# A change to a kernel

A Trainium2 kernel in raw Bass. Each change is traced through the code before it is run; then its result is given, and at the end why.

## The inputs

From the reference program:

~~~python
kernel_name = 'mk_decoder_postln_d2_seqx_r8_4c7071'
~~~

The reference program's inputs, by name, type and shape:

~~~text
x: float32 [8, 256, 128]
ctx_1024: float32 [8, 512, 128]
mask_BxS2_ff1: float32 [8, 512]
L0_attn_w_qkv: float32 [384, 128]
L0_attn_w_proj: float32 [128, 128]
L0_attn_b_proj: float32 [128]
L0_attn_rel_bias: float32 [257, 16]
L0_xattn_cos: float32 [512, 32]
L0_xattn_sin: float32 [512, 32]
L0_xattn_ln_lat_g: float32 [128]
L0_xattn_ln_lat_b: float32 [128]
L0_xattn_ln_ctx_g: float32 [128]
L0_xattn_ln_ctx_b: float32 [128]
L0_xattn_Wq: float32 [128, 1024]
L0_xattn_Wkv: float32 [128, 2048]
L0_xattn_Wo: float32 [1024, 128]
L0_xattn_bo: float32 [128]
L0_ffn_weight: float32 [128, 128]
L0_ffn_ln_gamma: float32 [128]
L0_ffn_ln_beta: float32 [128]
L1_attn_Wi: float32 [128, 128]
L1_attn_bi: float32 [128]
L1_attn_Ws: float32 [128, 128]
L1_attn_bs: float32 [128]
L1_attn_Wo: float32 [128, 128]
L1_attn_bo: float32 [128]
L1_attn_A: float32 [128, 128]
L1_attn_B: float32 [128, 128]
L1_attn_C: float32 [128, 128]
L1_xattn_wq: float32 [128, 128]
L1_xattn_wk: float32 [128, 128]
L1_xattn_wv: float32 [128, 128]
L1_xattn_ln_gamma: float32 [128]
L1_xattn_ln_beta: float32 [128]
L1_xattn_dense_w: float32 [128, 128]
L1_xattn_dense_b: float32 [128]
L1_ffn_weight: float32 [128, 128]
L1_ffn_bias: float32 [128]
~~~

## The kernel

This version passes the check below. Parts that the changes do not touch are left out, as marked.

~~~python
from collections import namedtuple
from contextlib import ExitStack
import numpy as np
import concourse.bass as bass
from concourse import mybir
F32 = mybir.dt.float32
F32R = mybir.dt.float32r
BF16 = mybir.dt.bfloat16
U32 = mybir.dt.uint32
ALU = mybir.AluOpType
ACT = mybir.ActivationFunctionType
AX_X = mybir.AxisListType.X
B, T, D = 8, 256, 128
S = 512
P = 128
QT = T // P
KB = S // P
NT = B * QT
H = 16
# ... lines 20 to 23 left out
DH = 64
HALF = DH // 2
PAIRS = H // 2
INNER = H * DH
# ... lines 28 to 61 left out
    if job in (D_Q, D_V):
        return 0
    return job
# ... lines 65 to 83 stand in the diff
    def add(key, kind, target, second, fixed=None):
        nonlocal bank
        bank = fixed or (second if second and bank == "p" else "p")
        engine = "dve" if kind[:4] == "keys" else "act"
        done[engine] += 1
        jobs[key] = Job(len(jobs) + 1, bank, last_of_bank.get(bank), (engine, done[engine]), target)
# ... lines 90 to 96 stand in the diff
    first = dict(done)
    for b in range(B):
        for p in range(PAIRS):
            for kind, target in prep_targets(p, b == B - 1).items():
                add((b, p, kind), kind, target, SECOND_BANK[p] if b < B - 1 else "o0")
    return jobs, queries_done, keys_done, done, first
JOB, QUERIES_DONE, KEYS_DONE, ALL_JOBS, FIRST_DONE = number_jobs()
def last_o0_job(b):
    return [j.done for key, j in JOB.items() if len(key) == 3 and key[0] == b and key[1] < 3 and j.bank == "o0"][-1]
LAST_D2_JOB = [j.done for j in JOB.values() if j.bank == "d2"][-1]
# ... lines 107 to 109 left out
Z_FIRST = 512
# ... lines 111 to 121 left out
def n(b, per, k):
    return b * per + k
class Chain:
    def __init__(self, eng, sem):
        self.eng, self.sem, self.k = eng, sem, 0
# ... lines 127 to 132 left out
def decoder(nc, a, out):
    with ExitStack() as ctx:
        def sb(name, shape, dt=F32):
            return ctx.enter_context(nc.sbuf_tensor(name, shape, dt))
        def sem(name):
            return ctx.enter_context(nc.semaphore(name))
# ... lines 139 to 145 left out
        prep_bank = {"p": bank_p, "o0": o0_bank, "d2": bank_d2, "s0": sc[:, 0, :], "s1": sc[:, 1, :], "o": ob}
# ... lines 147 to 155 left out
        w_qkv_t = sb("w_qkv_t", [P, 3 * D])
        w_proj_t = sb("w_proj_t", [P, D])
# ... lines 158 to 164 stand in the diff
        sin_t = sb("sin_t", [P, S])
        w_l1kv = sb("w_l1kv", [P, 2 * D])
# ... lines 167 to 195 left out
        ctx_t = sb("ctx_t", [P, S])
        cn = sb("cn", [P, KB, D])
        cn_raw = ctx_t
        cn_s = sb("cn_s", [P, 2, 2, S], F32R)
# ... lines 200 to 209 left out
        y = sb("y", [P, QT, D])
        lat = sb("lat", [P, QT, D])
# ... lines 212 to 217 stand in the diff
        qh = sb("qh", [P, 2, T])
        v = sb("v", [P, 2, KB, 2 * P])
# ... lines 220 to 225 left out
        mats = km[:, :, :].rearrange("p j t -> p (j t)").rearrange("p (k d) -> p k d", d=D)
        M_WI, M_WS, M_WO, M_A, M_B, M_C, M_FFN0, M_FFN1 = range(8)
# ... lines 228 to 238 left out
        kvm = mats[:, B:2 * B, :]
# ... lines 240 to 247 left out
        one_row = sin_t[0:1, :]
# ... lines 249 to 267 left out
        mats_in = sem("mats_in")
# ... lines 269 to 344 left out
        sin_kept = sem("sin_kept")
# ... lines 346 to 362 left out
        p_full = sem("p_full")
        y_full = sem("y_full")
        y_free = sem("y_free")
        p_free = {"act": sem("p_free_by_act"), "dve": sem("p_free_by_dve")}
        weights_high = sem("weights_high")
        weights_split = sem("weights_split")
        keys_split = sem("keys_split")
# ... lines 370 to 376 left out
        exp0_done = sem("exp0_done")
        rec0_ready = sem("rec0_ready")
# ... lines 379 to 384 stand in the diff
        unit_full = sem("unit_full")
        exp_done = sem("exp_done")
# ... lines 387 to 413 left out
        wkv_nat = prob[:, 0, :, :].rearrange("p k c -> p (k c)")
        wq_nat = prob[:, 1, 0:2, :].rearrange("p k c -> p (k c)")
# ... lines 416 to 419 left out
        def _(sp):
            loads = {rel_in: 0, proj_in: 0, trig_in: 0, first_in: 0, ctx_cols_in: 0, keep_in: 0, split_in: 0, weights_in: 0}
            def load(dst, src, slow=False, signal=weights_in):
                loads[signal] += 1
                sp.dma_start(dst, src, allow_slow_non_contiguous=slow).then_inc(signal, 16)
# ... lines 425 to 429 left out
            sp.dma_start(xb[:, :, :], a["x"][0].rearrange("(k p) d -> p k d", p=P)).then_inc(x_in, 16)
            sp.dma_start(cb[:, :, :], a["ctx_1024"][0].rearrange("(k p) d -> p k d", p=P)).then_inc(ctx_in, 16)
            sp.wait_ge(d_free, 1)
            sp.dma_start(scratch, rel_row).then_inc(scratch_out, 16)
# ... lines 434 to 438 left out
            sp.wait_ge(scratch_out, 16)
            for j in range(G):
                sp.dma_start(bias_mask[:, j:H:G, :], rows(scratch, (1, P), j * SCRATCH, [(G * SCRATCH, G), (1, BAND)])
                             ).then_inc(bias_in[j], 16)
            load(keep[:, :, :], a["mask_BxS2_ff1"].rearrange("b (k p) -> p b k", p=P), slow=True, signal=keep_in)
            load(wkv_nat, a["L0_xattn_Wkv"], signal=split_in)
            load(wq_nat, a["L0_xattn_Wq"], signal=split_in)
# ... lines 446 to 461 left out
            col("L1_xattn_ln_beta", L1_B)
            row("L1_xattn_dense_b", b_dense)
# ... lines 464 to 481 stand in the diff
                            (M_FFN1, "L1_ffn_weight")):
                sp.dma_start(mats[:, k, :], a[name]).then_inc(mats_in, 16)
            x4_of_batch = x4_dram.rearrange("k (i b) d -> b k i d", b=B)
            def rows_of_x4(k):
                sp.wait_ge(x4_out, 16 * k)
                sp.dma_start(x4_rows[k - 1:P:H, :, :], x4_of_batch[:, k - 1]).then_inc(x4_rows_in, 16)
            for k in range(1, WINDOWS + 2):
                if k - 1 < WINDOWS:
                    sp.wait_ge(x4_ready, k)
                    sp.dma_start(x4_dram[k - 1], x4[:, k - 1, :]).then_inc(x4_out, 16)
                if k >= 2:
                    w = k - 2
                    sp.wait_ge(att_ready, w + 1)
                    sp.dma_start(att_dram[w], att[:, w, :]).then_inc(att_out, 16)
                    if k == WINDOWS:
                        rows_of_x4(k)
                    sp.wait_ge(att_out, 16 * (w + 1))
                    sp.wait_ge(mixed_in, 16 * w)
                    sp.dma_start(mixed[:, w, :].rearrange("p (i e) -> p i e", e=HD),
# ... lines 501 to 505 left out
            for k, part in enumerate((slice(0, 4), slice(4, 8), slice(8, 12), slice(12, 14), slice(14, 16))):
                if k < 3:
                    sp.wait_ge(out_ready, k + 1)
                else:
                    sp.wait_ge(last_ready, k - 2)
                sp.dma_start(out_rows[:, part, :], f_all[:, part, :]).then_inc(out_done, 16)
            sp.wait_ge(out_done, 16 * 5)
        @block.gpsimd
        def _(pool):
# ... lines 515 to 545 left out
            def scale_and_bias(before):
                scale, bias = act_scale[:, 0, :], act_bias[:, :]
                pool.wait_ge(var_ready, before + 1)
                link(g.tensor_tensor(var_eps[:, 4:8], mv[:, 4:8, 1], epsilons[:, 0, 4:8], ALU.add))
                link(g.tensor_tensor(scale, var_eps[:, 4:8], minus_half[:, 4:8], ALU.pow))
# ... lines 551 to 557 stand in the diff
                    pool.wait_ge(x_in, n(b, 16, 16))
                    if after:
                        pool.wait_ge(x1_ready, b)
# ... lines 561 to 564 left out
                if slot in S_KV_SCALE:
                    half = S_KV_SCALE.index(slot)
                    scale = act_scale[:, 1 + half, :]
                    if half == 0:
                        if b == 0:
                            pool.wait_ge(keep_in, 16)
                            g.tensor_tensor(kv_factor[:, :, :, 1], keep[:, :, :], keep[:, :, :], ALU.mult)
                            g.tensor_copy(keep_pair[:, :, :, 0], keep[:, :, :])
                            link(g.tensor_tensor(keep_pair[:, :, :, 1], keep[:, :, :], keep[:, :, :], ALU.mult))
# ... lines 574 to 579 left out
                    g.tensor_tensor(scale, scale,
                                    kv_factor[:, b, 2 * half:2 * half + 2, :].rearrange("p k t -> p (k t)"),
                                    ALU.mult).then_inc(kv_scale_ready, 1)
                if slot in S_AFFINE:
# ... lines 584 to 587 left out
                    row, op = (l1_g, ALU.mult) if first else (l1_b, ALU.add)
# ... lines 589 to 604 left out
            def split_low(part, low, full, high):
                pool.wait_ge(weights_high, part + 1)
                return g.tensor_tensor(low, full, high.bitcast(F32), ALU.subtract)
            pool.wait_ge(d_full, 2)
            pool.wait_ge(scratch_out, 16)
            g.memset(prob1[:, :, 0:WINDOW], 0.0).then_inc(zeros_ready, 1)
            self_attention(0, S_CTX, 0)
# ... lines 612 to 623 stand in the diff
            rotate(1)
            def rstd_of_f(b):
                rstd_of(0, b, QT, 1e-3, half=1, ready=f_var, done=f_rstd)
            def batch(b, last=False):
                for p in range(PAIRS):
                    pair = n(b, PAIRS, p)
                    def slots(lo, hi):
                        for i in range(lo, hi if not last else lo):
                            self_attention(b + 1, PER_PAIR * p + i, SELF_NORMS * (b + 1))
                    slots(0, 2)
                    pool.wait_ge(clamped, 2 * pair + 1)
                    if pair >= 2:
                        pool.wait_ge(o_full, pair - 1)
                    pp = prob[:, p % 2]
                    first = g.tensor_tensor(psum[:, p % 2, :], pp[:, 0, :], pp[:, 1, :], ALU.add)
                    if pair == B * PAIRS - 1:
# ... lines 640 to 642 left out
                    pool.wait_ge(clamped, 2 * pair + 2)
# ... lines 644 to 646 left out
                    slots(2, 5)
                    if p + 2 < PAIRS or not last:
                        rotate(pair + 2)
                    if p == 0 and b >= 1:
                        rstd_of(b - 1, 0, QT, EPS_LN, ready=y_var_ready, done=y_rstd_ready)
                    slots(5, 6)
# ... lines 653 to 658 left out
            pool.wait_ge(p_free["dve"], ALL_JOBS["dve"])
# ... lines 660 to 672 left out
            def finish_dense(k):
                pool.wait_ge(dense_normed, k + 1)
                link(g.tensor_tensor(mixed[:, k, :], mixed[:, k, :], l1_g[:, :], ALU.mult))
# ... lines 676 to 693 left out
            def affine_of(k, count=4):
# ... lines 695 to 703 left out
                g.tensor_tensor(tail_bias[:, at], tail_bias[:, at], minus_one[:, 0:count], ALU.mult).then_inc(rstd_ready, 1)
# ... lines 705 to 726 left out
        def _(act):
# ... lines 728 to 763 left out
            def self_attention(b, slot, norms):
# ... lines 765 to 794 left out
                if slot == S_CN:
                    by_feature = dict(scale=cols[:, CTX_G:CTX_G + 1], bias=cols[:, CTX_B:CTX_B + 1])
                    evacuate(b, A_CN, cn_raw[:, :], bank_a[:, :], free=False, **by_feature)
                    s.activation(cn_s[:, b % 2, 0, :], bank_a[:, :], ACT.Identity, **by_feature).then_inc(a_free, 1)
            def values(job, half):
                act.wait_ge(p_full, job.full)
                s.activation(v[:, job.target % 2, 2 * half:2 * half + 2, :],
                             prep_bank[job.bank].rearrange("p (k c) -> p k c", k=2),
                             ACT.Identity).then_inc(p_free["act"], 1)
            def queries(job):
                act.wait_ge(p_full, job.full)
                s.activation(qh[:, job.target % 2, :], prep_bank[job.bank][:, 0:T],
                             ACT.Identity).then_inc(p_free["act"], 1)
# ... lines 808 to 827 left out
            s.activation(cn_s[:, 0, 0, :], bank_p[:, :], ACT.Identity, **by_feature).then_inc(cn_kept, 1)
# ... lines 829 to 838 left out
            s.activation(sin_t[:, :], bank_d2[:, :], ACT.Identity, scale=sign[:, 0:1]).then_inc(sin_kept, 1)
# ... lines 840 to 850 left out
            def keep_turned(job, dst, src):
                act.wait_ge(ta_full, job)
                s.activation(dst, src, ACT.Identity).then_inc(ta_free, 1)
# ... lines 854 to 857 left out
            def batch(b, last=False):
                for p in range(PAIRS):
                    pair = n(b, PAIRS, p)
                    def exps(u):
                        act.wait_ge(unit_full, 2 * pair + u + 1)
                        if pair >= 2 and u == 0:
                            act.wait_ge(o_full, pair - 1)
                        s.activation(prob[:, p % 2, 2 * u:2 * u + 2, :].rearrange("p k (h q) -> p h k q", h=2),
                                     sc[:, 0:2, :].rearrange("p h (k q) -> p h k q", k=2), ACT.Exp,
                                     scale=DH ** -0.5).then_inc(exp_done, 1)
                    def slots(lo, hi):
                        for i in range(lo, hi if not last else lo):
                            self_attention(b + 1, PER_PAIR * p + i, SELF_NORMS * (b + 1))
# ... lines 871 to 921 left out
            def apply_affine(k, dst, src, count, ready):
                act.wait_ge(rstd_ready, late_norms + k + 1)
                for i in range(count):
                    at = 4 * (k % 2) + i
                    last = s.activation(dst[:, i, :], src[:, i, :], ACT.Identity, scale=rstd[:, at:at + 1],
# ... lines 927 to 966 left out
        def _(dve):
            chain = Chain(dve, dve_chain)
            link = chain.link
# ... lines 970 to 976 stand in the diff
            w.tensor_copy(rel_row[:, P - 1:P + WINDOW], bank_d[0:H, 0:WINDOW + 1]).then_inc(d_free, 1)
            dve.wait_ge(d_full, 2)
            w.tensor_copy(w_qkv_t[:, :], bank_d2[:, 0:3 * D])
            w.tensor_copy(w_proj_t[:, :], bank_d2[:, 3 * D:4 * D]).then_inc(d_free, 1)
            def prepare_trig():
                dve.wait_ge(trig_in, 16 * 2)
                for t in range(2):
                    last = w.tensor_copy(trig_rep[:, t],
                                         trig_nat[:, t].unsqueeze(2).broadcast_to([P, KB, 4, HALF]))
# ... lines 986 to 998 left out
            def keep_cos():
                dve.wait_ge(trig_full, 1)
                w.tensor_copy(cos_t[:, :], bank_d[:, :]).then_inc(cos_kept, 1)
# ... lines 1002 to 1014 left out
            def normalize(dsts, tiles, half=0):
                for i, (dst, tile) in enumerate(zip(dsts, tiles)):
                    at = 4 * half + i
                    last = w.tensor_scalar(dst, tile, mv[:, at, 0:1], rstd[:, at:at + 1], ALU.subtract, ALU.mult)
# ... lines 1019 to 1043 left out
            def self_attention(b, slot, norms):
# ... lines 1045 to 1049 left out
                if slot == S_Q:
                    bank_ready(b, D_Q)
                    w.tensor_scalar(q0[:, :], bank_d[:, 0:T], HD ** -0.5, None, ALU.mult).then_inc(d_free, 1)
                if slot == S_V:
                    bank_ready(b, D_V)
                    for t in range(QT):
                        last = w.tensor_tensor(vm[:, t],
                                               bank_d2[:, t * D:(t + 1) * D].unsqueeze(1).broadcast_to([P, G, D]),
                                               quad_mask[:, :, :], ALU.mult)
                    last.then_inc(d_free, 1)
                if slot in S_SCORE:
# ... lines 1061 to 1070 left out
                    if at % 2 == 1:
                        dve.wait_ge(d_free, n(b, DVE_JOBS, SETUP_D + D_SCORE + at + 1))
                        w.tensor_scalar(neg_max[:, :, j, :], row_max[:, :, j, :], -1.0, None,
                                        ALU.mult).then_inc(neg_ready, 1)
# ... lines 1075 to 1081 left out
                if slot == S_DIVIDE:
                    dve.wait_ge(o0_full, n(b, 1, 1))
                    dve.wait_ge(a_free, n(b, ACT_JOBS, SETUP_A + A_REC + 1) if b >= 1 else FIRST_REC)
                    w.tensor_tensor(o0[:, :], o0_bank[:, 0:T], rec_t[:, :], ALU.mult).then_inc(o0_ready, 1)
# ... lines 1086 to 1101 left out
                if slot == S_KV_SUM:
                    bank_ready(b, D_KV)
                    w.tensor_copy(kv_sums[:, b, D:D + 2], bank_d[:, D:D + 2])
                    link(w.tensor_tensor(kv_sums[:, b, 0:D], bank_d[:, 0:D], l1_g[:, :], ALU.mult))
                    w.scalar_tensor_tensor(out=kv_sums[:, b, 0:D], in0=l1_b[:, :], scalar=kv_sums[:, b, D + 1:D + 2],
                                           in1=kv_sums[:, b, 0:D], op0=ALU.mult, op1=ALU.add).then_inc(d_free, 1)
# ... lines 1108 to 1111 left out
                if slot == S_CN_LOW:
# ... lines 1113 to 1115 left out
                        dve.wait_ge(a_free, n(b, ACT_JOBS, SETUP_A + A_CN + 1))
                    raw = cn_raw if b >= 1 else cn_raw_first
# ... lines 1118 to 1131 stand in the diff
            def first_score(at):
# ... lines 1133 to 1157 stand in the diff
            dve.wait_ge(ctx_full, 1)
            w.tensor_copy(ctx_t[:, :], bank_p[:, :]).then_inc(ctx_kept, 1)
# ... lines 1160 to 1163 left out
            first_score(7)
            centre_weights()
# ... lines 1166 to 1195 stand in the diff
                bank = ob
                dve.wait_ge(o_full, pair + 1)
                if p == 0 and b >= 1:
                    dve.wait_ge(y_full, b)
                elif pair >= 1:
                    dve.wait_ge(on_ready, pair)
                link(w.reciprocal(o_rec[:, :], bank[:, T:2 * T]))
                w.tensor_tensor(on[:, p, :], bank[:, 0:T], o_rec[:, :], ALU.mult).then_inc(on_ready, 1)
            def add_output(b):
                dve.wait_ge(x1p_ready, b + 1)
                dve.wait_ge(y_full, b + 1)
# ... lines 1207 to 1217 left out
            def round8(dst, src, lev, scale):
                link(w.tensor_scalar(src, src, scale, None, ALU.mult))
                link(w.tensor_scalar(lev.bitcast(U32), src.bitcast(U32), 0x7F800000, None, ALU.bitwise_and))
                link(w.tensor_scalar(lev, lev, FP8_MIN_NORMAL, FP8_ROUND, ALU.max, ALU.mult))
                link(w.tensor_tensor(src, src, lev, ALU.add))
                return w.tensor_tensor(dst, src, lev, ALU.subtract)
# ... lines 1224 to 1235 left out
            def beside_last_batch(p):
# ... lines 1237 to 1242 left out
                if p == 1:
                    dve.wait_ge(mats_in, 16 * 8)
                    w.tensor_reduce(w_top[:, :], mats[:, M_FFN1, :], AX_X, ALU.max, apply_absolute_value=True)
                    w.tensor_reduce(cell(F_SUM), mats[:, M_FFN0, :], AX_X, ALU.add,
                                    apply_absolute_value=True).then_inc(red_ready, 1)
                if p == 3:
                    dve.wait_ge(td_full, 1)
                    w.tensor_reduce(diag2[0:1, 1:2], bank_d[0:1, P:2 * P], AX_X, ALU.max)
                    w.tensor_scalar(cell(BETA), bank_d[:, 0:1], 1.0 / (D * D), None, ALU.mult).then_inc(td_free, 1)
# ... lines 1252 to 1254 left out
                    link(w.tensor_scalar(w_round, mats[:, M_FFN0, :], cell(INV_BETA), ROUND, ALU.mult, ALU.add))
# ... lines 1256 to 1262 left out
                if p == 6:
                    hm = head_mask[:, :].unsqueeze(1).unsqueeze(3).broadcast_to([P, B, H, HD])
                    w.tensor_tensor(kvm.rearrange("p b (h d) -> p b h d", d=HD),
                                    kv_sums[:, 0:B, 0:D].rearrange("p b (h d) -> p b h d", d=HD), hm,
                                    ALU.mult).then_inc(kvm_ready, 1)
# ... lines 1268 to 1273 left out
            def quantize_weights():
                dve.wait_ge(td_free, 3)
                link(w.reciprocal(cell(Q_SCALE + 1), cell(Q_SCALE + 1)))
                link(w.tensor_scalar(cell(Q_SCALE + 1), cell(Q_SCALE + 1), FP8_MAX, None, ALU.mult))
                round8(w8[:, 0, :], mats[:, M_FFN1, :], w8_level, cell(Q_SCALE + 1)).then_inc(w_top_ready, 1)
            def batch(b, last=False):
                for p in range(PAIRS):
                    pair = n(b, PAIRS, p)
                    def clamp(hf):
                        dve.wait_ge(exp_done, 2 * pair + hf + 1)
# ... lines 1284 to 1286 left out
                    def add_last_sums():
                        dve.wait_ge(last_sum_begun, 1)
                        dve.wait_ge(clamped, 2 * pair + 2)
                        link(w.tensor_tensor(psum[:, p % 2, :], psum[:, p % 2, :], prob[:, p % 2, 2, :], ALU.add))
                        w.tensor_tensor(psum[:, p % 2, :], psum[:, p % 2, :], prob[:, p % 2, 3, :],
                                        ALU.add).then_inc(last_sum_ready, 1)
                    def slots(lo, hi):
# ... lines 1294 to 1303 stand in the diff
                        attended(pair - 1)
# ... lines 1305 to 1314 stand in the diff
                    if p == 0 and b >= 1:
                        normalize_output(b - 1)
# ... lines 1317 to 1324 left out
            dve.wait_ge(y_full, B)
# ... lines 1326 to 1345 left out
            w.tensor_scalar(cell(F_SCALE), cell(F_ALL), cell(BETA), 1.0 / QB, ALU.mult, ALU.mult)
            link(w.reciprocal(cell(F_INV), cell(F_ALL)))
            def quantize_f(k):
                part = f_by_half[:, k // 2, 4 * (k % 2):4 * (k % 2) + 4, :]
                link(w.tensor_scalar(part, part, QB, cell(F_INV), ALU.mult, ALU.mult))
                limit = float(np.float32(QB - 1e-5))
                w.tensor_scalar(part, part, -limit, limit, ALU.max, ALU.min).then_inc(f_quantized, 1)
            pre3 = (t4, k_cos[:, :].rearrange("p (t d) -> p t d", d=D))
            def add_product(k):
# ... lines 1355 to 1361 left out
                w.scalar_tensor_tensor(out=pre3[k % 2], in0=bank[:, :].rearrange("p (t d) -> p t d", d=D),
                                       scalar=cell(F_SCALE), in1=x2_by_half[:, half, part, :], op0=ALU.mult,
# ... lines 1364 to 1391 left out
            def rectify_queries(k):
# ... lines 1393 to 1399 left out
                w.tensor_tensor(k_weighed.rearrange("p (i b) -> p i b", b=B), q1_t.rearrange("p (i b) -> p i b", b=B),
                                key_sums, ALU.mult).then_inc(q1_ready, 1)
            def divide_attended(k):
# ... lines 1403 to 1405 left out
                w.tensor_tensor(att[:, k, :].rearrange("p (h e) -> p h e", e=HD),
                                ob[:, 0:P].rearrange("p (h e) -> p h e", e=HD),
                                den[:, :].unsqueeze(2).broadcast_to([P, H, HD]), ALU.mult).then_inc(att_ready, 1)
# ... lines 1409 to 1499 left out
            w.tensor_scalar(cell(Q_SCALE), cell(Q_SCALE), FP8_MAX, None, ALU.mult).then_inc(q_scale_ready, 1)
# ... lines 1501 to 1503 left out
            w.tensor_scalar(cell(Q_INV), cell(Q_INV), -SHIFT, None, ALU.mult).then_inc(td_free, 1)
            def quantize(k):
                part = slice(4 * k, 4 * k + 4)
                lev, low = level[:, part, :], scaled_down[:, part, :]
# ... lines 1508 to 1515 left out
            def add_last(k):
# ... lines 1517 to 1522 left out
                w.scalar_tensor_tensor(out=res, in0=bank_d[:, :].rearrange("p (t d) -> p t d", d=D),
                                       scalar=cell(Q_INV), in1=res, op0=ALU.mult, op1=ALU.add).then_inc(td_free, 1)
# ... lines 1525 to 1553 left out
        def _(pe):
# ... lines 1555 to 1557 left out
            def split_mm(out_ap, a_high, a_low, b_high, b_low, **kw):
                mm(out_ap, a_high, b_low, start=True, stop=False, **kw)
                mm(out_ap, a_low, b_high, start=False, stop=False, **kw)
                return mm(out_ap, a_high, b_high, start=False, stop=True, **kw)
# ... lines 1562 to 1573 left out
            def turn_probs(at, bank):
                for i, (qt, j, kt, g) in enumerate(jobs[at]):
                    h = 4 * g + j
                    src = prob0[:, h, :] if qt == 0 else prob1[:, h, kt * P:(kt + 1) * P]
# ... lines 1578 to 1591 left out
            def self_attention(b, slot):
# ... lines 1593 to 1597 left out
                def weigh_values(t):
                    a_job(A_TURN + t + 1)
                    if t == 0 and b >= 1:
                        engine, count = last_o0_job(b - 1)
                        pe.wait_ge(p_free[engine], count)
# ... lines 1603 to 1621 left out
                if slot == S_V:
                    bank = d_job(D_V)
                    if b == 1:
                        for engine in FIRST_DONE:
                            pe.wait_ge(p_free[engine], FIRST_DONE[engine])
# ... lines 1627 to 1686 left out
            def prep_of(job):
                if job.before is not None:
# ... lines 1689 to 1699 stand in the diff
                c = slice(job.target * 2 * P, (job.target + 1) * 2 * P)
                for k in range(2):
                    kb = slice((2 * half + k) * P, (2 * half + k + 1) * P)
                    last = split_mm(bank[:, k * 2 * P:(k + 1) * 2 * P], cn_s[:, b % 2, 0, kb], cn_s[:, b % 2, 1, kb],
                                    wv_s[:, 0, c], wv_s[:, 1, c], skip_group_check=True)
                last.then_inc(p_full, 1)
            def prep_queries(job, b):
                bank = prep_of(job)
                c = slice(job.target * P, (job.target + 1) * P)
                split_mm(bank[:, 0:T], wq_s[:, 0, c], wq_s[:, 1, c], lat_s[:, b % 2, 0, :],
                         lat_s[:, b % 2, 1, :]).then_inc(p_full, 1)
# ... lines 1711 to 1793 left out
            last.then_inc(a_full, 1)
            first_weigh(TURNS - 1).then_inc(o0_full, 1)
# ... lines 1796 to 1806 stand in the diff
            self_attention(0, S_KV_SUM)
            prep_values(JOB["values 1", 0], 0, 1)
            pe.wait_ge(weights_in, 16 * SETUP_LOADS)
            pe.wait_ge(lat_ready, 1)
            for qt in range(QT):
# ... lines 1812 to 1819 stand in the diff
                pe.wait_ge(on_ready, n(b, PAIRS, PAIRS))
                for p in range(PAIRS):
# ... lines 1822 to 1824 left out
                product.then_inc(y_full, 1)
            def values_of(pair):
                b, q = divmod(pair, PAIRS)
# ... lines 1828 to 1830 left out
                elif pair >= 1:
                    pe.wait_ge(on_ready, pair)
                for kb in range(KB):
                    if kb % 2 == 0:
                        pe.wait_ge(clamped, 2 * pair + kb // 2 + 1)
                    for h in range(2):
                        lo = P * (q % 2) + DH * h
                        mm(o[DH * h:DH * (h + 1), 0:T], v[:, (q // 2) % 2, kb, lo:lo + DH],
                           prob[:, q % 2, kb, T * h:T * (h + 1)], start=(kb == 0), stop=(kb == KB - 1),
                           skip_group_check=True)
            def sum_of(pair):
                q = pair % PAIRS
                if pair + 1 < B * PAIRS:
                    pe.wait_ge(psum_ready, pair + 1)
                else:
                    pe.wait_ge(last_sum_ready, 1)
                for h in range(2):
                    last = mm(ob[DH * h:DH * (h + 1), T:2 * T], ones[:, 0:DH],
# ... lines 1849 to 1868 left out
            def beside_last_batch(p):
                if p == 2:
                    engine, count = LAST_D2_JOB
                    pe.wait_ge(p_free[engine], count)
                if p >= 2:
                    output_of_last(p - 2)
                if p == 1:
                    pe.wait_ge(a_free, SETUP_A + B * ACT_JOBS)
                    pe.wait_ge(mats_in, 16 * 8)
                    for k, m in enumerate((M_A, M_B, M_WO)):
                        last = turn(bank_a[:, k * P:(k + 1) * P], mats[:, m, :])
# ... lines 1880 to 1888 left out
                if p == 4:
                    pe.wait_ge(td_free, 1)
                    mm(bank_d[:, 0:D], mats[:, M_WI, :], b_t, start=True, stop=True, skip_group_check=True)
                    mm(bank_d[:, D:2 * D], mats[:, M_WS, :], a_t, start=True, stop=True, skip_group_check=True)
                    mm(bank_d[:, 2 * D:3 * D], mats[:, M_C, :], wo_t, start=True, stop=True, skip_group_check=True)
                    mm(bank_d[0:1, 3 * D:4 * D], cols[:, BI_COL:BI_COL + 1], b_t, start=True, stop=True,
                       skip_group_check=True).then_inc(td_full, 1)
                if p == 6:
                    pe.wait_ge(td_free, 2)
                    mm(bank_d[:, 0:D], mats[:, M_WS, :], g_t, start=True, stop=True, skip_group_check=True)
# ... lines 1899 to 1905 left out
            def batch(b, last=False):
                for p in range(PAIRS):
                    pair = n(b, PAIRS, p)
                    def unit(u):
                        if u == 0:
                            pe.wait_ge(kr_ready, pair + 1)
                            pe.wait_ge(p_free["act"], QUERIES_DONE[pair])
                        if 2 * pair + u >= 1:
                            pe.wait_ge(exp_done, 2 * pair + u)
                        for k in range(2):
                            kb = 2 * u + k
                            for h in range(2):
                                rows_of = slice(DH * h, DH * (h + 1))
# ... lines 1919 to 1921 left out
                    def slots(lo, hi):
                        for i in range(lo, hi if not last else lo):
                            self_attention(b + 1, PER_PAIR * p + i)
                    def prep(kind, make, *args):
# ... lines 1926 to 1933 stand in the diff
                        if p == PAIRS - 2 and not last:
                            pe.wait_ge(o0_ready, b + 2)
                        if p == 4 and not last:
# ... lines 1937 to 1943 stand in the diff
                        sum_of(pair - 1)
                    slots(1, 2)
                    unit(1)
# ... lines 1947 to 1953 stand in the diff
                        prep("values 1", prep_values, 1)
                        slots(5, 6)
                    else:
                        prep("values 0", prep_values, 0)
                        slots(2, 4)
# ... lines 1959 to 1965 stand in the diff
                        beside_last_batch(p)
            for b in range(0, B - 1):
# ... lines 1968 to 1973 left out
            output_of_last(PAIRS - 1).then_inc(y_full, 1)
            for engine in ALL_JOBS:
                pe.wait_ge(p_free[engine], ALL_JOBS[engine])
# ... lines 1977 to 2011 left out
            def z_third(part, third):
                lo = Z_FIRST + P * part
                for half in range(0, P, HALF_ROWS):
                    of = slice(half, half + HALF_ROWS)
                    bank = cf[of, lo:lo + P]
                    if third == 0:
                        mm(bank, bwi_t[:, of], x3_t[:, lo:lo + P], start=(lo % 512 == 0), stop=False,
                           skip_group_check=True)
                    elif third == 1:
                        mm(bank, aws_t[:, of], x3_t[:, lo - B:lo + P - B], start=False, stop=False,
# ... lines 2022 to 2024 left out
            def step(t):
                pe.wait_ge(h_ready, t)
                for lo in range(0, P, HALF_ROWS):
                    last = mm(cf[lo:lo + HALF_ROWS, t * B:(t + 1) * B], a_t[:, lo:lo + HALF_ROWS],
# ... lines 2029 to 2191 left out
def kernel(**inputs):
# ... lines 2193 to 2198 left out
    for name in _INS:
        arr = _np.ascontiguousarray(inputs[name])
        arrays[f"in_{name}_dram"] = arr
        args[name] = nc.dram_tensor(f"in_{name}_dram", arr.shape, _mybir.dt.from_np(arr.dtype),
                                    kind="ExternalInput").ap()
# ... lines 2204 to 2207 left out
~~~

## The check

Each version is built for the chip and then run in the instruction-level simulator with its race detector on. The run must end, and the outputs must be finite and agree with the reference within bounds. A version can fail by a data race, a semaphore race, a deadlock, NaN or inf, wrong values, a read of memory that it has not written, or a refusal by the build. The simulator fills memory that was never written with NaN and refuses most reads of bytes that still belong to an earlier tile. The race detector takes semaphore waits and drains, with what follows from them, as order. Queue order serves between TensorE's matmuls and transposes, except in the row-tile case below; on another engine it does not order a compute instruction's write after an earlier compute instruction's read, whatever the distance. It also counts as data races, when nothing orders them, two engines on one PSUM bank and 32-partition quadrant, reads included; two matmuls from different row tiles of one tiling mode into one bank and quadrant; and two Pool instructions in which different Q7 cores both read or both write the same 16 partitions, the cores being counted from each operand's start partition. A wait on an engine's compute instruction covers its earlier compute instructions. Most reads of SBUF or PSUM bytes last written under another tensor's name are refused, padding included.

## Change 1, to the kernel above

~~~diff
--- before.py
+++ after.py
@@ -65,19 +65,17 @@
 def prep_targets(p, last):
     target = {}
     if p == PAIRS - 1:
-        return {} if last else {"keys a": 1, "values 0": 0, "values 1": 0, "queries": 0, "keys b": 1}
+        return {} if last else {"keys": 1, "values 0": 0, "values 1": 0, "queries": 0}
     if p + 2 < PAIRS or not last:
-        target["keys a"] = (p + 2) % PAIRS
+        target["keys"] = (p + 2) % PAIRS
     target["queries"] = p + 1
-    if p + 2 < PAIRS or not last:
-        target["keys b"] = (p + 2) % PAIRS
     if p % 2 == 1:
         target["values 0"] = target["values 1"] = (p + 1) // 2
     return target
 Job = namedtuple("Job", "full bank before done target")
-FIRST_JOBS = {("keys a", 0): 0, ("keys b", 0): 0, ("values 0", 0): 0, ("values 1", 0): 0, ("keys a", 1): 1,
-              ("keys b", 1): 1, ("queries", 0): 0}
-FIRST_BANKS = ("p", "d2", "s0", "s1", "o", "p", "s0")
+FIRST_JOBS = {("keys", 0): 0, ("values 0", 0): 0, ("values 1", 0): 0, ("keys", 1): 1, ("queries", 0): 0}
+FIRST_BANKS = ("p", "s0", "s1", "o", "s0")
+SWAPS = 4 * 16
 SECOND_BANK = ("o0", "o0", "o0", None, "d2", "d2", "o0", "o0")
 def number_jobs():
     jobs, queries_done, keys_done, done, bank, last_of_bank = {}, [], [], {"act": 0, "dve": 0}, None, {}
@@ -90,7 +88,7 @@
         last_of_bank[bank] = jobs[key].done
         if kind == "queries":
             queries_done.append(done[engine])
-        if kind == "keys b":
+        if kind == "keys":
             keys_done.append(done[engine])
     for ((kind, k), target), first_bank in zip(FIRST_JOBS.items(), FIRST_BANKS):
         add((kind, k), kind, target, None, first_bank)
@@ -158,7 +156,6 @@
         wq_s = sb("wq_s", [P, 2, INNER], F32R)
         wk_s = sb("wk_s", [P, 2, INNER], F32R)
         wv_s = sb("wv_s", [P, 2, INNER], F32R)
-        wkx_s = sb("wkx_s", [P, 2, INNER], F32R)
         sign = sb("sign", [P, 1])
         wo = sb("wo", [P, PAIRS, D])
         cos_t = sb("cos_t", [P, S])
@@ -212,6 +209,7 @@
         lat_raw = x_t
         lat_s = sb("lat_s", [P, 2, 2, T], F32R)
         k_cos = sb("k_cos", [P, S])
+        k_raw = sb("k_raw", [P, S])
         k_sin = sb("k_sin", [P, S])
         cn_raw_first = k_sin
         kr = sb("kr", [P, 2, S])
@@ -379,6 +377,7 @@
         o0_full = sem("o0_full")
         o0_ready = sem("o0_ready")
         lat_ready = sem("lat_ready")
+        k_swapped = sem("k_swapped")
         kr_ready = sem("kr_ready")
         y_var_ready = sem("y_var_ready")
         y_rstd_ready = sem("y_rstd_ready")
@@ -464,18 +463,36 @@
             row("L1_ffn_bias", b_ffn)
             assert loads == {rel_in: 1, proj_in: 1, trig_in: 2, first_in: FIRST_LOADS, ctx_cols_in: 2, keep_in: 1, split_in: 2,
                              weights_in: SETUP_LOADS}, loads
-            def load_next(b, src):
+            def load_x(b, src):
                 sp.wait_ge(a_free, n(b, ACT_JOBS, SETUP_A + A_X + 1) if b >= 1 else FIRST_X)
                 sp.wait_ge(xbp_ready, n(b, 1, 1))
                 sp.dma_start(xb[:, :, :], a["x"][src].rearrange("(k p) d -> p k d", p=P)).then_inc(x_in, 16)
+            def load_ctx(b, src):
                 if b == 0:
                     sp.wait_ge(ctx_kept, 1)
                 else:
                     sp.wait_ge(a_free, n(b, ACT_JOBS, SETUP_A + A_CTX + 1))
                 sp.wait_ge(cn_ready, n(b, 1, 1))
                 sp.dma_start(cb[:, :, :], a["ctx_1024"][src].rearrange("(k p) d -> p k d", p=P)).then_inc(ctx_in, 16)
-            for b in range(1, B):
-                load_next(b - 1, b)
+            def swap_halves(key):
+                sp.wait_ge(p_free["dve"], KEYS_DONE[key])
+                if key >= 1:
+                    sp.wait_ge(kr_ready, key)
+                for lo in range(0, P, HALF):
+                    other = lo + HALF if lo % DH == 0 else lo - HALF
+                    sp.dma_start(k_sin[lo:lo + HALF, :], k_raw[other:other + HALF, :]).then_inc(k_swapped, 16)
+            load_x(0, 1)
+            load_ctx(0, 1)
+            swap_halves(0)
+            swap_halves(1)
+            for b in range(B):
+                for p in range(PAIRS):
+                    if p == 1 and b + 2 < B:
+                        load_x(b + 1, b + 2)
+                    if p == 4 and b + 2 < B:
+                        load_ctx(b + 1, b + 2)
+                    if p + 2 < PAIRS or b + 1 < B:
+                        swap_halves(n(b, PAIRS, p) + 2)
             sp.wait_ge(y_full, B - 1)
             for k, name in ((M_WI, "L1_attn_Wi"), (M_WS, "L1_attn_Ws"), (M_WO, "L1_attn_Wo"), (M_A, "L1_attn_A"),
                             (M_B, "L1_attn_B"), (M_C, "L1_attn_C"), (M_FFN0, "L0_ffn_weight"),
@@ -551,7 +568,7 @@
                 link(g.tensor_tensor(bias, mv[:, 4:8, 0], scale, ALU.mult))
                 g.tensor_tensor(bias, bias, minus_one[:, :], ALU.mult).then_inc(rstd_ready, 1)
             def rotate(key):
-                pool.wait_ge(p_free["dve"], KEYS_DONE[key])
+                pool.wait_ge(k_swapped, SWAPS * (key + 1))
                 g.tensor_tensor(kr[:, key % 2, :], k_cos[:, :], k_sin[:, :], ALU.add).then_inc(kr_ready, 1)
             def self_attention(b, slot, norms, after=True):
                 if slot == S_X:
@@ -612,12 +629,7 @@
             pool.wait_ge(proj_in, 16)
             self_attention(0, S_X, 0, after=False)
             self_attention(0, S_KV_SCALE[0], 0)
-            swapped = "c (h t d) -> c t h d"
-            split_low(0, wk_s[:, 1, :], wkv_nat[:, 0:INNER], wk_s[:, 0, :])
-            for t in range(2):
-                high, low = (wkx_s[:, k, :].rearrange(swapped, t=2, d=HALF)[:, t] for k in range(2))
-                last = split_low(1, low, wkv_nat[:, 0:INNER].rearrange(swapped, t=2, d=HALF)[:, 1 - t], high)
-            last.then_inc(keys_split, 1)
+            split_low(0, wk_s[:, 1, :], wkv_nat[:, 0:INNER], wk_s[:, 0, :]).then_inc(keys_split, 1)
             self_attention(0, S_KV_SCALE[1], 0)
             for slot in (*S_AFFINE, S_PROJ, S_X1):
                 self_attention(0, slot, 0)
@@ -970,7 +982,7 @@
             w = nc.vector
             for block_row in range(4):
                 lo = HALF * block_row
-                w.memset(sign[lo:lo + HALF, :], 1.0 if block_row % 2 == 1 else -1.0)
+                w.memset(sign[lo:lo + HALF, :], -1.0 if block_row % 2 == 1 else 1.0)
             w.memset(rel_row, MASKED).then_inc(rel_ready, 1)
             dve.wait_ge(rel_ready, 1)
             dve.wait_ge(d_full, 1)
@@ -1118,14 +1130,18 @@
                     w.tensor_tensor(cn_s[:, b % 2, 1, :], raw[:, :], cn_s[:, b % 2, 0, :].bitcast(F32),
                                     ALU.subtract).then_inc(cn_split, 1)
             def keys(job, key, part):
-                dve.wait_ge(p_full, job.full)
                 bank = prep_bank[job.bank][:, :]
-                if part == "a":
+                if part == "cos":
+                    dve.wait_ge(p_full, job.full)
                     if key >= 1:
                         dve.wait_ge(kr_ready, key)
-                    w.tensor_tensor(k_cos[:, :], bank, cos_t[:, :], ALU.mult).then_inc(p_free["dve"], 1)
+                    w.tensor_tensor(k_cos[:, :], bank, cos_t[:, :], ALU.mult)
                 else:
-                    w.tensor_tensor(k_sin[:, :], bank, sin_t[:, :], ALU.mult).then_inc(p_free["dve"], 1)
+                    if key >= 1:
+                        dve.wait_ge(k_swapped, SWAPS * key)
+                    else:
+                        dve.wait_ge(sin_kept, 1)
+                    w.tensor_tensor(k_raw[:, :], bank, sin_t[:, :], ALU.mult).then_inc(p_free["dve"], 1)
             def odd_turn(at):
                 dve.wait_ge(odd_full, at // 2 + 1)
                 w.tensor_copy(pt[:, 1, :], ob[:, :]).then_inc(odd_free, 1)
@@ -1133,25 +1149,21 @@
                 if at % 2 == 0:
                     dve.wait_ge(bias_in[at // 2], 16)
                 self_attention(0, S_SCORE[at], 0)
-            def first_keys(part, key):
-                keys(JOB[f"keys {part}", key], key, part)
-            swapped = "c (h t d) -> c t h d"
+            def first_keys(key):
+                for part in ("cos", "sin"):
+                    keys(JOB["keys", key], key, part)
             def split_high(part):
                 dve.wait_ge(split_in, 16 * 2)
                 if part == 0:
                     last = w.tensor_copy(wk_s[:, 0, :], wkv_nat[:, 0:INNER])
                 if part == 1:
-                    for t in range(2):
-                        last = w.tensor_copy(wkx_s[:, 0, :].rearrange(swapped, t=2, d=HALF)[:, t],
-                                             wkv_nat[:, 0:INNER].rearrange(swapped, t=2, d=HALF)[:, 1 - t])
+                    last = w.tensor_copy(wq_s[:, 0, :], wq_nat)
                 if part == 2:
-                    last = w.tensor_copy(wq_s[:, 0, :], wq_nat)
-                if part == 3:
                     last = w.tensor_copy(wv_s[:, 0, :], wkv_nat[:, INNER:2 * INNER])
                 last.then_inc(weights_high, 1)
             def split_low(part):
                 dve.wait_ge(weights_high, part + 1)
-                full, t = ((wq_nat, wq_s), (wkv_nat[:, INNER:2 * INNER], wv_s))[part - 2]
+                full, t = ((wq_nat, wq_s), (wkv_nat[:, INNER:2 * INNER], wv_s))[part - 1]
                 w.tensor_tensor(t[:, 1, :], full, t[:, 0, :].bitcast(F32), ALU.subtract).then_inc(weights_split, 1)
             for slot in (S_CTX, S_Q, S_V):
                 self_attention(0, slot, 0)
@@ -1166,30 +1178,27 @@
             odd_turn(3)
             measure_kv(0, 0)
             split_high(0)
-            split_high(1)
             odd_turn(5)
             prepare_trig()
             self_attention(0, S_CN_LOW, 0)
-            split_high(2)
+            split_high(1)
             odd_turn(7)
             keep_cos()
             measure_kv(0, 1)
-            split_high(3)
-            split_low(2)
+            split_high(2)
+            split_low(1)
             odd_turn(9)
             invert_sums(0)
             odd_turn(11)
             self_attention(0, S_DIVIDE, 0)
-            split_low(3)
+            split_low(2)
             self_attention(0, S_PROJ, 0)
-            first_keys("a", 0)
+            first_keys(0)
             self_attention(0, S_RELU, 0)
             self_attention(0, S_X1, 0)
-            first_keys("b", 0)
             self_attention(0, S_LATN, 0)
-            first_keys("a", 1)
             self_attention(0, S_LAT, 0)
-            first_keys("b", 1)
+            first_keys(1)
             self_attention(0, S_KV_SUM, 0)
             def attended(pair):
                 b, p = divmod(pair, PAIRS)
@@ -1294,10 +1303,11 @@
                         for i in range(lo, hi if not last else lo):
                             self_attention(b + 1, PER_PAIR * p + i, SELF_NORMS * (b + 1))
                     def keys_job(part):
-                        if (b, p, f"keys {part}") in JOB:
-                            keys(JOB[b, p, f"keys {part}"], pair + 2, part)
-                    keys_job("a")
+                        if (b, p, "keys") in JOB:
+                            keys(JOB[b, p, "keys"], pair + 2, part)
+                    keys_job("cos")
                     clamp(0)
+                    keys_job("sin")
                     slots(0, 1)
                     slots(1, 2)
                     if pair >= 1:
@@ -1305,10 +1315,7 @@
                     clamp(1)
                     if pair == B * PAIRS - 1:
                         add_last_sums()
-                    slots(2, 3)
-                    keys_job("b")
-                    slots(3, 4)
-                    slots(4, 5)
+                    slots(2, 5)
                     if p == 0 and b >= 1:
                         add_output(b - 1)
                     slots(5, 6)
@@ -1689,11 +1696,10 @@
                     engine, count = job.before
                     pe.wait_ge(p_free[engine], count)
                 return prep_bank[job.bank]
-            def prep_keys(job, b, part):
+            def prep_keys(job, b):
                 bank = prep_of(job)
                 c = slice(job.target * P, (job.target + 1) * P)
-                weights = wk_s if part == "a" else wkx_s
-                split_mm(bank[:, :], weights[:, 0, c], weights[:, 1, c], cn_s[:, b % 2, 0, :],
+                split_mm(bank[:, :], wk_s[:, 0, c], wk_s[:, 1, c], cn_s[:, b % 2, 0, :],
                          cn_s[:, b % 2, 1, :]).then_inc(p_full, 1)
             def prep_values(job, b, half):
                 bank = prep_of(job)
@@ -1796,11 +1802,9 @@
             pe.wait_ge(keys_split, 1)
             pe.wait_ge(cn_split, 1)
             pe.wait_ge(kv_free, 2)
-            prep_keys(JOB["keys a", 0], 0, "a")
+            prep_keys(JOB["keys", 0], 0)
             pe.wait_ge(cos_kept, 1)
             self_attention(0, S_PROJ)
-            pe.wait_ge(sin_kept, 1)
-            prep_keys(JOB["keys b", 0], 0, "b")
             pe.wait_ge(weights_split, 2)
             pe.wait_ge(d_free, SETUP_D + D_SCORE + 8)
             prep_values(JOB["values 0", 0], 0, 0)
@@ -1812,8 +1816,7 @@
                 last = turn(bank_a[:, qt * P:(qt + 1) * P], lat[:, qt, :])
             last.then_inc(a_full, 1)
             pe.wait_ge(odd_free, TURNS // 2)
-            prep_keys(JOB["keys a", 1], 0, "a")
-            prep_keys(JOB["keys b", 1], 0, "b")
+            prep_keys(JOB["keys", 1], 0)
             pe.wait_ge(lat_split, 1)
             prep_queries(JOB["queries", 0], 0)
             def output(b):
@@ -1926,8 +1929,8 @@
                         if (b, p, kind) not in JOB:
                             return
                         job = JOB[b, p, kind]
-                        of_next = p == PAIRS - 1 or kind[:4] == "keys" and p == PAIRS - 2
-                        if of_next and kind == "keys a":
+                        of_next = p == PAIRS - 1 or kind == "keys" and p == PAIRS - 2
+                        if of_next and kind == "keys":
                             pe.wait_ge(cn_split, b + 2)
                         if of_next and kind == "queries":
                             pe.wait_ge(lat_split, b + 2)
@@ -1937,7 +1940,7 @@
                             pe.wait_ge(d_free, n(b + 1, DVE_JOBS, SETUP_D + D_PROJ))
                         make(job, b + 1 if of_next else b, *args)
                     unit(0)
-                    prep("keys a", prep_keys, "a")
+                    prep("keys", prep_keys)
                     slots(0, 1)
                     if pair >= 1:
                         values_of(pair - 1)
@@ -1947,7 +1950,6 @@
                     if p < PAIRS - 1:
                         prep("queries", prep_queries)
                         slots(2, 3)
-                        prep("keys b", prep_keys, "b")
                         slots(3, 4)
                         prep("values 0", prep_values, 0)
                         slots(4, 5)
@@ -1959,7 +1961,6 @@
                         prep("values 1", prep_values, 1)
                         slots(4, 6)
                         prep("queries", prep_queries)
-                        prep("keys b", prep_keys, "b")
                     if p == 0 and b >= 1:
                         output(b - 1)
                     if last:
~~~

### Trace

1. The diff, hunk by hunk.
- `prep_targets`, `FIRST_JOBS`, `FIRST_BANKS`, `SWAPS`: two key jobs become one `"keys"`. First banks are p, s0, s1, o, s0, and `SWAPS = 64`.
- `number_jobs`: `keys_done` is appended at each `"keys"`.
- `wkx_s` goes (8 KiB per partition); `k_raw` [P, S] (2 KiB) and semaphore `k_swapped` arrive.
- SP: `load_next` splits into `load_x` and `load_ctx`; `swap_halves` issues four SBUF-to-SBUF DMAs from `k_raw` to `k_sin`.
- Pool: `rotate` waits on `k_swapped`; the `wkx_s` low split goes.
- DVE: `sign` is flipped; `keys` writes `k_cos` and `k_raw`; `split_high` and `split_low` are renumbered; key calls move.
- PE: `prep_keys` runs once per key; the `sin_kept` wait goes.

2. Job numbering. The first jobs are keys 0 (full 1, bank p, dve 1), values 0 (2, s0, act 1), values 1 (3, s1, act 2), keys 1 (4, o, dve 2) and queries 0 (5, s0, act 3, before = values 0). PE order is keys 0, S_PROJ, values 0, values 1, keys 1, queries, so the `full` numbers match. Each key is one dve job, so `KEYS_DONE[key] = key + 1`.

3. Job order in the batch. Before the last batch, for p < 7 with even p, `prep_targets` gives keys, queries; for odd p it adds values 0, values 1. PE issues keys, queries, values 0, values 1. For p = 7 the dict is keys, values 0, values 1, queries, and PE issues keys early, then values 0, values 1, queries. The orders agree.

4. Do banks alternate safely? `bank = fixed or (second if second and bank == "p" else "p")`. After the first jobs `bank` is "s0", so keys of pair 0 take p, queries take o0 and keys of pair 1 take p. With p = 1 the jobs are keys p, queries o0, values 0 p, values 1 o0. p = 2: keys p, queries o0. p = 3 has second None, so all four are p. p = 4: the last was p, so keys take d2 and queries p. p = 5: keys d2, queries p, values 0 d2, values 1 p. p = 6: keys o0, queries p. p = 7: keys o0, values 0 p, values 1 o0, queries p.

5. Do these banks clash with the next batch's self-attention? `last_o0_job(b)` takes the last job with p < 3 in o0, and PE waits for it before `weigh_values(0)`. For b = 0 that is queries at p = 2 (act). Waiting for only one engine would matter if a dve o0 job were outstanding, but in batch 0 every o0 job at p < 3 is an act job. For the o0 jobs at p = 6, `if p == PAIRS - 2 and not last: pe.wait_ge(o0_ready, b + 2)` stands before them, in a context partly left out. `pe.wait_ge(d_free, ... D_PROJ)` at p = 4 covers d2.

6. Do the first o0 and d2 jobs have predecessors? Bank p in batch 0 has before = keys 0's done. Queries at p = 0 in o0 has before None; o0's earlier reader is S_DIVIDE on DVE, which precedes `keys(1)` on DVE. PE `unit(0)` waits `kr_ready >= 1` and exp counts. `o0_ready` is incremented by DVE. Did any wait that went away cover this? PE `unit(0)` of pair 0 waits `kr_ready` 1, which follows `k_swapped`, then `p_free["dve"] >= 1`, which follows keys 0 on DVE. Keys 0 comes after S_DIVIDE on the DVE queue, and a wait covers the engine's earlier instructions. S_DIVIDE is covered.

7. Last batch: banks use "o0" as second for all p. p = 0: the bank at the end of batch 6 is p (queries at p = 7), so keys take o0, queries p. p = 1: keys o0, queries p, values 0 o0, values 1 p. `LAST_D2_JOB` is then the last d2 job from batch 6, values 0 at p = 5, an act job. It was already drained by later waits. At batch boundaries b ≥ 1, keys at p = 0 also take o0. p = 1: keys o0, queries p, values 0 o0, values 1 p; p = 2: keys o0, queries p. Now `last_o0_job(b)` for b ≥ 1 is keys at p = 2, a dve job with its own count.

8. For b ≥ 1, o0 jobs at p < 3 include values 0 at p = 1 (act) and then keys at p = 2 (dve), each chained by `before`: keys at p = 2 was written after `p_free["act"]` reached values 0's count. One wait on the last job therefore covers them. p = 3 has second None: previous bank p, all p. p = 4: keys d2, queries p. The same layout follows, ending in p at queries of p = 7.

9. Is a d2 job at p = 4 ordered after d2's other users in every batch? `pe.wait_ge(d_free, n(b + 1, DVE_JOBS, SETUP_D + D_PROJ))` stands under `if p == 4 and not last`, in `prep` before `make`. S_V of the next batch uses d2: `if b == 1` waits `FIRST_DONE` for both engines; for later b lines are left out. In batch b, the d2 jobs at p = 5 (keys, dve, and values 0, act) finish long before slot S_V of batch b + 2; values 0's `before` chains run through later jobs. d2's previous user chain stays the same kind.

10. Is `p_free["act"]`'s `FIRST_DONE` relevant for banks s0 and s1? The `unit(0)` of pair 0 writes `sc[:, 0:2]`. It waits `p_free["act"] >= QUERIES_DONE[0] = 3`, which covers s0 and s1 reads by act. The old layout had keys 1 "b" in s0 with dve; now keys 1 uses bank o. `values_of(0)` writes ob: at pair 0 the printed lines give `elif pair >= 1: wait on_ready`, with the first branch left out. It runs at pair 1, after `prep("keys")` for p = 1, whose before is keys p = 0 (bank p, dve 3). PE waited `p_free["dve"] >= 3`, above 2, so keys 1's read of ob is done.

11. Does keys 1 write ob after `odd_turn(11)`? `pe.wait_ge(odd_free, TURNS // 2)` stands directly before it.

12. Key 0 on DVE: `keys(..., "cos")` waits `p_full >= 1` and writes `k_cos`. PE reaches `p_full` 1 before its wait on `cos_kept`; `cos_t` is written on DVE by `keep_cos`. A same-engine read-after-write needs order: `keep_cos` precedes many DVE waits. The earlier kernel read `cos_t` in the same way; later links such as S_DIVIDE waiting on `o0_full` and PE's `pe.wait_ge(cos_kept, 1)` before S_PROJ close it, since DVE's S_PROJ waits on that PE job.

13. `sin_t` is written by ACT with `sin_kept`. "sin" at key 0 waits `sin_kept >= 1`. The PE wait on `sin_kept` that went also guarded bank use: `sin_t` comes from bank_d2, which the next d2 writer must respect. Keys b 0 used to be in d2; now the d2 jobs remain. d2's first new job is at p = 4 of batch 0, and S_V of batch 1 comes in an early slot. Does PE still have an order after ACT's read? ACT's `sin_kept` precedes its queries job, and PE `unit(0)` waits `p_free["act"] >= 3`. That closes it, unless batch 0's later d2 turns are left out.

14. Does S_PROJ or S_KV_SUM write d2 in between? S_KV_SUM uses bank_d, and S_PROJ's bank is `d_job(D_PROJ)`; `if job in (D_Q, D_V): return 0` hints at separate treatment, the remaining lines being left out. `D_PROJ` guards d2 at p = 4, so d2 may be S_PROJ's bank. In batch 0, S_PROJ on PE comes right after `pe.wait_ge(cos_kept, 1)`, and formerly before the `sin_kept` wait as well, so the removal did not alter S_PROJ. The S_LAT turns use bank_a. Values 0 waits `weights_split` 2 and `D_SCORE + 8`, bank s0.

15. `cn_raw_first = k_sin`. ACT writes it for batch 0, DVE S_CN_LOW reads it before `cn_split`. First overwrite: previously DVE keys b 0, now the SP DMA after `p_free["dve"] >= 1`. DVE keys 0 follows S_CN_LOW, so the read is ordered.

16. `k_sin` loop. `swap_halves(key)` waits `p_free["dve"] >= key + 1` (`k_raw` written) and `kr_ready >= key` (Pool read `k_sin` for key - 1). Pool `rotate(key)` waits `k_swapped >= 64(key + 1)`: four DMAs of 16. DMAs from key + 1 cannot fill early, because they wait for `kr_ready >= key + 1`, which follows the full 64. DVE overwrites `k_raw` for key after `k_swapped >= 64*key`, so the source reads are done. `k_cos` is overwritten after `kr_ready >= key`.

17. Does `rotate` see `k_cos`? The "cos" write carries no increment, but the following "sin" instruction on DVE does, and a wait on it covers earlier ones. `k_swapped` reaches Pool through SP's wait.

18. DMA legality: fp32 to fp32, [32, 512] on both sides, contiguous rows. Partition ranges: lo = 0 takes 32, lo = 32 takes 0, lo = 64 takes 96, lo = 96 takes 64. All 128 are written.

19. Sign algebra. The old form was k_sin[i] = k[swap i]·sin[i]·sign[i], sign -1 on the first half. The new form is k_sin[i] = k[o]·sin[o]·sign_new[o]. For i in the first half, o is the second, sign_new = -1; for i in the second, +1. sin repeats over both halves through `broadcast_to([P, KB, 4, HALF])`, so sin[o] = sin[i]. The values match, provided `sign` has no other user; only the ACT line is printed.

20. Deadlock on SP. The order is `load_x(0,1)`, `load_ctx(0,1)`, swap 0, swap 1, then the loop. `load_x(0)` waits `FIRST_X` and `xbp_ready >= 1`; `load_ctx(0)` waits `ctx_kept`, `cn_ready >= 1`. These complete in the setup, `xbp_ready` by Pool's S_X. Does `xbp_ready` depend on a swap? `xbp` is made in the setup before `rotate(0)`. Fine.

21. Loop: swap of key pair + 2 needs DVE keys in pair p. At b = 0, p = 1: `load_x(1, 2)` waits `a_free` for A_X of batch 1 and `xbp_ready >= 2`, both produced in early slots of batch 0. If S_X sat in a slot processed later than pair 1's keys, SP would stall swap 3, which Pool needs at `rotate(3)` inside p = 1 after slots(2,5). Pool's first five slots of p = 1 run before it. A_X is an early job in PE slots of p = 0 (S_X is among the first). Pool S_X waits `x_in >= n(b,16,16)`, and with `after` waits `x1_ready >= b`, produced earlier. The slot constants are left out.

22. `load_ctx` at p = 4 waits for A_CTX of batch b + 1 and `cn_ready >= b + 2`. `cn_ready` follows normalisation of ctx for the next batch; at p = 6 PE's keys wait for the `cn_split` that comes of it. If it fell in a slot of p ≥ 5, swap 6 would stall, and Pool `rotate(6)` at p = 4 would block Pool before p = 5 slots. The slot table is in left-out lines.

23. `x_in` timing: batch 2's x is loaded at b = 0, p = 1, before its use at b = 1. At b = 6, `b + 2 < B` fails: loads cover src 2..7 for b = 0..5, with src 1 in the prologue. All seven are present.

24. Tail: b = 7 swaps run for p < 6, keys up to 63. Pool's condition is `p + 2 < PAIRS or not last`, the same set. SP then waits `y_full` 7. The mats DMAs go into `mats`, an alias of `km`, untouched by the swaps. They are issued later than before, yet `mats_in >= 128` is needed at p = 1 of the last batch by DVE, and by PE.

25. That last item needs a closer trace. SP reaches the mats loads only after `swap_halves(n(7, 5) + 2)`, which waits `p_free["dve"] >= KEYS_DONE[63] = 64`. Key 63 is computed at b = 7, p = 5. DVE `beside_last_batch(1)` holds `dve.wait_ge(mats_in, 16 * 8)`, run in the p = 1 trip of the last batch. PE `beside_last_batch(1)` waits the same at the end of its p = 1 trip.

26. Could the loads in fact be issued earlier? `for b in range(B): for p in range(PAIRS): ... swap_halves(...)` encloses b = 7 wholly, and `sp.wait_ge(y_full, B - 1)` follows it at the outer indentation. The loads are by `sp.dma_start(mats[:, k, :], a[name]).then_inc(mats_in, 16)`; no other `mats_in` producer is printed. In the old order SP waited only `y_full` 7 and loaded during p = 0 or 1 of the last batch.

27. The cycle: SP at b = 7, p = 2 runs `swap_halves(60)`, waiting `p_free["dve"] >= 61`. Keys 60 are read by DVE in `keys_job` at p = 2, pair 58. DVE is stopped in p = 1 on `mats_in >= 128`, and PE likewise before its p = 2 `prep("keys")`. `mats_in` comes only from SP after its loop. Nothing breaks it: DVE and PE wait for SP, and SP waits for DVE. The DVE call of `beside_last_batch(p)` is in left-out lines, but the PE call `if last: ... beside_last_batch(p)` is printed at the end of the p trip.

28. Weighing. Data order on `k_raw`, `k_sin` and the banks closes, and the sign algebra holds. The slot positions behind `load_x` and `load_ctx` stay unseen. The SP ordering in the last batch gives a certain circular wait on every schedule, unless the simulator stops on something earlier. The forecast is a deadlock in batch 7 at pair trip 1.

Verdict before the run: it deadlocks (chance of passing: 5 in 100).

### Result

The version deadlocked.

~~~text
DeadlockException: Deadlock detected!
simulate(): machine quiescent with 14 timeline(s) still parked — deadlock:
  Core 0: SP waits for DVE, DVE waits for SP.
  Core 0: SP is stuck at I-491 (EventSemaphore, just before kernel.py:483): p_free_by_dve (Sem202) is 60 and must be >= 61. DVE I-6112 (TensorTensor, kernel.py:1144) would add 1, but comes 5 instructions after I-6104, where DVE is stuck; 3 more instructions would add to it.
  Core 0: DVE is stuck at I-6104 (TensorReduce, kernel.py:1254): mats_in (Sem100) is 0 and must be >= 128. SP I-515 (DMACopy, kernel.py:500) would add 16, but comes 20 instructions after I-491, where SP is stuck; 7 more instructions would add to it.
  Core 0: PE is stuck at I-11450 (Matmult, kernel.py:1564): mats_in (Sem100) is 0 and must be >= 128. SP I-515 (DMACopy, kernel.py:500) would add 16, but comes 20 instructions after I-491, where SP is 
~~~

## Trying a fix

Step 27 found this cycle: SP, in `swap_halves(60)`, has `p_free_by_dve` 60 and needs 61; DVE, before the job that adds it, has `mats_in` 0 and needs 128. Those loads must be issued between the swaps of pairs 57 and 58. PE's part of the message is cut.

~~~diff
--- before.py
+++ after.py
@@ -486,6 +486,6 @@
             swap_halves(0)
             swap_halves(1)
-            for b in range(B):
-                for p in range(PAIRS):
+            def feed(lo, hi):
+                for b, p in (divmod(pair, PAIRS) for pair in range(lo, hi)):
                     if p == 1 and b + 2 < B:
                         load_x(b + 1, b + 2)
@@ -494,4 +494,5 @@
                     if p + 2 < PAIRS or b + 1 < B:
                         swap_halves(n(b, PAIRS, p) + 2)
+            feed(0, n(B - 1, PAIRS, 2))
             sp.wait_ge(y_full, B - 1)
             for k, name in ((M_WI, "L1_attn_Wi"), (M_WS, "L1_attn_Ws"), (M_WO, "L1_attn_Wo"), (M_A, "L1_attn_A"),
@@ -499,4 +500,5 @@
                             (M_FFN1, "L1_ffn_weight")):
                 sp.dma_start(mats[:, k, :], a[name]).then_inc(mats_in, 16)
+            feed(n(B - 1, PAIRS, 2), B * PAIRS)
             x4_of_batch = x4_dram.rearrange("k (i b) d -> b k i d", b=B)
             def rows_of_x4(k):
~~~

Swap 59 needs only the key job at the start of trip 1, and `y_full` 7 comes from PE's trip 0, so SP can issue all eight matrices before swap 60. The `y_full` wait still guards `mats`, and every swap is issued once. The remaining risk is a later fault that the deadlock hid, such as tail code reusing `k_sin` or a bank in left-out lines. All earlier batches ran, which favours a pass. Chance of passing: 87 in 100.

The patched version passed the check.

The pass confirms that the deadlock is cured and that no second fault lay behind it in the simulator; the patched version was not run on a chip. "must be issued between" is too strict: ahead of swap 59 would do too. "needs only the key job" is false: swap 59 also waits for `kr_ready` 59, from `rotate(58)`.

## Why change 1 failed

SP runs one in-order stream, so a load placed after a loop waits for all that the loop waits for. Before the change SP had no swaps: after its last `load_next` it waited only for `y_full` before loading, and that protected the `mats_in` waits.

The rule, a circular semaphore wait, comes from the code. A chip would hang too (not run): the Trainium skill on debugging hangs names unsatisfiable semaphore waits as a cause.

The trace in hindsight. The forecast of a deadlock was right. Steps 25 to 27 decided it.

Steps 6 and 10 each hold a false detail. Step 6: "PE `unit(0)` waits `kr_ready >= 1` and exp counts"; at pair 0 the guard `if 2 * pair + u >= 1` skips the `exp_done` wait, and the step's conclusion rests on `kr_ready` alone. Step 10: "The old layout had keys 1 "b" in s0 with dve"; the old `FIRST_BANKS` put `("keys b", 1)`, sixth, in "p", and the second "s0" belonged to queries 0. The conclusion about s0 and s1 does not need it.

Steps 21 and 22 left the slot positions behind `load_x` and `load_ctx` open; SP reached batch 7, p = 2, so neither stalled it. Steps 5, 9, 13 and 14 leaned partly on left-out lines; the pass of the patched version speaks for them in the simulator only. Step 27 rested on an unprinted DVE call, which the message confirms.

To carry over. When per-iteration work is added to an in-order issuing queue, check each load left after the new loop: if a consumer waits for it before producing something that the loop itself waits for, in the same iteration or a later one, the queue closes a cycle.
